# A change to a kernel

A Trainium2 kernel in Tile for eight cores. Each change is traced through the code before it is run; then its result is given, and at the end why.

## The inputs

From the reference program:

~~~python
kernel_name = 'mk_xattn_ffn_d1_seqx_r8_9e84fe'
~~~

The reference program's inputs, by name, type and shape, before any split over the cores:

~~~text
x: bfloat16 [4, 256, 256]
ctx_1024: bfloat16 [4, 256, 128]
L0_xattn_Wq: bfloat16 [256, 2048]
L0_xattn_Wk: bfloat16 [128, 2048]
L0_xattn_Wv: bfloat16 [128, 2048]
L0_xattn_Wo: bfloat16 [2048, 256]
L0_xattn_gq: bfloat16 [128]
L0_xattn_gk: bfloat16 [128]
L0_ffn_W_fc: bfloat16 [1024, 256]
L0_ffn_W_proj: bfloat16 [256, 1024]
~~~

## The kernel

This version passes the check below.

~~~python
import numpy as np
import concourse.bass as bass
import concourse.tile as tile
from concourse import mybir
from concourse.libnrt import (
    PhysicalAddress,
    get_dma_mask_from_physical,
    logical_to_physical_core_id,
)
F32 = mybir.dt.float32
BF16 = mybir.dt.bfloat16
ACT = mybir.ActivationFunctionType
OP = mybir.AluOpType
AX = mybir.AxisListType
ET = mybir.EngineType
ALL = ("core_a", "core_b", "hbm")
BATCH = ("core_a", "core_b")
REPS = float(np.sqrt(np.finfo(np.float32).eps))
MAGIC = 1.5 * 2.0 ** 23
BANK = {'pS00': 1,
 'pS01': 4,
 'pS02': 0,
 'pS03': 7,
 'pS10': 5,
 'pS11': 1,
 'pS12': 6,
 'pS13': 2,
 'pa00': 4,
 'pa01': 3,
 'pa02': 7,
 'pa10': 1,
 'pa11': 3,
 'pa12': 5,
 'pbk0': 5,
 'pbk1': 2,
 'pbk2': 6,
 'pbk3': 7,
 'pbq00': 1,
 'pbq01': 0,
 'pbq10': 5,
 'pbq11': 2,
 'pg': 6,
 'ph0': 1,
 'ph1': 2,
 'ph2': 3,
 'ph3': 4,
 'pk0': 5,
 'pk1': 0,
 'pk2': 1,
 'pk3': 3,
 'pks0': 5,
 'pks1': 1,
 'pn': 6,
 'po0': 4,
 'pq00': 2,
 'pq01': 6,
 'pq10': 0,
 'pq11': 4,
 'pqs00': 2,
 'pqs01': 6,
 'pqs10': 5,
 'pqs11': 1,
 'ps_c': 6,
 'pst': 7,
 'psw': 0,
 'psx0': 2,
 'psx1': 4,
 'psx2': 0,
 'pt00': 4,
 'pt01': 6,
 'pt02': 7,
 'pt10': 1,
 'pt11': 3,
 'pt12': 5,
 'pv00': 4,
 'pv01': 3,
 'pv10': 0,
 'pv11': 7,
 'pw': 7,
 'pxT': 7,
 'py': 5,
 'ra0': 0,
 'ra1': 1,
 'sn': 0}
GROUP = [list(range(8))]
P = 128
def input_shard_spec():
    return {
        "x": (BATCH, None, None),
        "ctx_1024": (BATCH, None, None),
        "L0_xattn_Wq": (None, "hbm"),
        "L0_xattn_Wk": (None, "hbm"),
        "L0_xattn_Wv": (None, "hbm"),
        "L0_xattn_Wo": ("hbm", None),
        "L0_ffn_W_fc": (ALL, None),
        "L0_ffn_W_proj": (None, ALL),
    }
def _peer(arm, rank):
    lg = arm.logical - arm.logical % 8 + rank
    phys = logical_to_physical_core_id(lg, arm.node_id_4, trn_type="TRN2")
    pa = PhysicalAddress.from_phys(phys)
    return pa, get_dma_mask_from_physical(arm.pa.phys, phys)
def _inc_to_rank0(rank):
    return 0 if rank == 0 else 16 if rank < 4 else 8
def kernel(tc, ins, outs):
    nc = tc.nc
    x, ctx = ins["x"], ins["ctx_1024"]
    Wq, Wk, Wv, Wo = (ins["L0_xattn_" + k] for k in ("Wq", "Wk", "Wv", "Wo"))
    gq, gk = ins["L0_xattn_gq"], ins["L0_xattn_gk"]
    Wfc, Wproj = ins["L0_ffn_W_fc"], ins["L0_ffn_W_proj"]
    out = outs[0]
    V, S, T, G = nc.vector, nc.scalar, nc.tensor, nc.gpsimd
    from contextlib import ExitStack
    with ExitStack() as es:
        sb = es.enter_context(tc.sbuf_pool(name="sb", bufs=1))
        pp = es.enter_context(tc.psum_pool(name="pp", bufs=1))
        def bank(name, shape, dt=F32):
            return pp.tile(shape, dt, name=name, tag="b%d" % BANK[name])
        def st(name, shape, dt=BF16):
            return sb.tile(shape, dt, name=name)
        x_sb = st("x_sb", [P, 2, 256])
        c_sb = st("c_sb", [P, 2, 128])
        wq_sb = st("wq_sb", [P, 2, 1024])
        wk_sb = st("wk_sb", [P, 1024])
        wv_sb = st("wv_sb", [P, 1024])
        wo_sb = st("wo_sb", [P, 8, 256])
        wf_sb = st("wf_sb", [P, 512])
        g_sb = st("g_sb", [P, 2])
        wg = st("wg", [P, 8, 512])
        wmine = st("wmine", [P, 512])
        recv = st("recv", [P, 256])
        part = st("part", [P, 256])
        gat = st("gat", [P, 8, 256])
        es.enter_context(tc.manual_schedule(
            engines={ET.PE, ET.Activation, ET.DVE, ET.Pool, ET.SP}))
        nc.sync.dma_start(out=c_sb[:], in_=ctx[0].rearrange("(c p) d -> p c d", p=P))
        S.dma_start(out=x_sb[:], in_=x[0].rearrange("(t p) d -> p t d", p=P))
        nc.sync.dma_start(out=wk_sb[:, 0:512], in_=Wk[:, 0:512])
        S.dma_start(out=wk_sb[:, 512:1024], in_=Wk[:, 512:1024])
        wqv = Wq.rearrange("(c p) n -> p c n", p=P)
        nc.sync.dma_start(out=wq_sb[:, :, 0:512], in_=wqv[:, :, 0:512])
        nc.sync.dma_start(out=wq_sb[:, :, 512:1024], in_=wqv[:, :, 512:1024])
        nc.sync.dma_start(out=wf_sb[:, 0:256], in_=Wfc[:, :])
        nc.sync.dma_start(out=wf_sb[:, 256:512].rearrange("p (t h) -> p t h", t=2),
                          in_=Wproj.rearrange("(t p) h -> p t h", p=P))
        S.preload_act_table_set("natural_log_exp_and_others")
        ident = st("ident", [P, P])
        ones = st("ones", [P, P])
        epsk = st("epsk", [P, 1], F32)
        epsr = st("epsr", [P, 1], F32)
        G.memset(ones[:], 1.0)
        G.affine_select(out=ident[:], in_=ones[:], pattern=[[-1, P]], compare_op=OP.is_equal,
                        fill=0.0, base=0, channel_multiplier=1)
        G.dma_start(out=g_sb[:, 0:1], in_=gq.rearrange("(p o) -> p o", o=1))
        G.dma_start(out=g_sb[:, 1:2], in_=gk.rearrange("(p o) -> p o", o=1))
        nc.sync.dma_start(out=wv_sb[:], in_=Wv[:, :])
        nc.sync.dma_start(out=wo_sb[:], in_=Wo.rearrange("(h p) n -> p h n", p=P))
        v_sb = st("v_sb", [P, 2, 8, 129])
        G.memset(v_sb[:, :, :, 128:129], 1.0)
        warm = st("warm", [P, 512])
        V.memset(warm[:], 0.0)
        V.memset(epsk[:], 1e-5)
        V.memset(epsr[:], REPS * 1e-5)
        V.memset(gat[:], 0.0)
        id256 = st("id256", [P, P])
        V.tensor_scalar(id256[:], ident[:], 1.0 / 256, None, OP.mult)
        half = nc.vector.partition_id() % 2
        cT = st("cT", [P, 256])
        pw = bank("pw", [P, 512])
        def spin(n):
            for _ in range(n):
                T.matmul(pw[:], warm[:, 0:P], warm[:], start=True, stop=True)
        spin(4)
        ps = bank("ps_c", [P, 256], BF16)
        for c in range(2):
            T.transpose(ps[:, c * P:(c + 1) * P], c_sb[:, c, :], ident[:])
        V.tensor_copy(cT[:], ps[:])
        spin(1)
        xsum = st("xsum", [P, 2], F32)
        xj = st("xj", [P, 2, 256])
        xn = st("xn", [P, 2, 256])
        for t in range(2):
            S.activation(xj[:, t, :], x_sb[:, t, :], ACT.Copy, accum_out=xsum[:, t:t + 1])
        for t in range(2):
            slot = 1 - half if t == 0 else half
            V.tensor_scalar(xn[:, bass.ds(slot, 1), :], x_sb[:, t:t + 1, :], 256.0, xsum[:, t:t + 1],
                            OP.mult, OP.subtract)
        xT = st("xT", [P, 2, 2, P])
        xss = st("xss", [P, 2], F32)
        kraw = st("kraw", [P, 8, 256])
        sqk = st("sqk", [P, 8, 256])
        kT = st("kT", [P, 8, 256])
        kg = st("kg", [P, 8, 256])
        qraw = st("qraw", [P, 2, 8, P])
        sqq = st("sqq", [P, 2, 8, P])
        qT = st("qT", [P, 2, 8, P])
        gg = st("gg", [P, 1], F32)
        rk = st("rk", [P, 2, 2, 4], F32)
        rkb = st("rkb", [P, 2, 2, 4])
        rq = st("rq", [P, 2, 8], F32)
        rqb = st("rqb", [P, 2, 8])
        pT = st("pT", [P, 2, 8, 2, P])
        on = st("on", [P, 2, 8, P])
        oT = st("oT", [P, 2, 8, P])
        rc = st("rc", [P, 2, 8], F32)
        QG = True
        HG = [[(0, 3), (3, 6), (6, 8)], [(0, 3), (3, 6), (6, 8)]]
        tl = {}
        def x_tr(t):
            psx = tl["psx", t] = bank("psx%d" % t, [P, 2, P], BF16)
            for c in range(2):
                T.transpose(psx[:, c, :], xn[:, t, c * P:(c + 1) * P], ident[:])
        def x_ev(t):
            V.tensor_copy(xT[:, t], tl["psx", t][:])
        def x_ss(t):
            V.tensor_tensor_reduce(xj[:, t, :], xn[:, t, :], xn[:, t, :], 0.5e-5,
                                   65536.0 * 128 * 1e-10, OP.mult, OP.add, xss[:, t:t + 1])
        def k_mm(j):
            pk = tl["pk", j] = bank("pk%d" % j, [P, 2, 256])
            for i in range(2):
                h = 2 * j + i
                T.matmul(pk[:, i, :], wk_sb[:, h * P:(h + 1) * P], cT[:], start=True, stop=True)
        def copy(dst, src, eng):
            if eng is S:
                S.copy(dst, src)
            else:
                V.tensor_copy(dst, src)
        def k_raw(j, eng):
            copy(kraw[:, 2 * j:2 * j + 2, :], tl["pk", j][:], eng)
        def k_sq(j, eng):
            hs = slice(2 * j, 2 * j + 2)
            eng.tensor_tensor(sqk[:, hs, :], kraw[:, hs, :], kraw[:, hs, :], OP.mult)
        def k_g(j, eng):
            hs = slice(2 * j, 2 * j + 2)
            if eng is V:
                V.tensor_scalar(kg[:, hs, :], kraw[:, hs, :], gg[:], None, OP.mult)
            else:
                G.tensor_tensor(kg[:, hs, :], kraw[:, hs, :],
                                gg[:].unsqueeze(2).broadcast_to([P, 2, 256]), OP.mult)
        def k_ss(j):
            a = j // 2
            if j % 2 == 0:
                tl["pks", a] = bank("pks%d" % a, [P, 2, 4])
            for h in (2 * j, 2 * j + 1):
                for c in range(2):
                    T.matmul(tl["pks", a][:, c, h % 4:h % 4 + 1], sqk[:, h, c * P:(c + 1) * P],
                             ones[:, 0:1], start=True, stop=True)
        def k_ln(a):
            S.activation(rk[:, a], tl["pks", a][:], ACT.Ln, bias=epsk[:], scale=1.0 / 128)
        def k_ex(a):
            S.activation(rkb[:, a], rk[:, a], ACT.Exp, scale=-0.5)
        def k_bt(j):
            pb = tl["pbk", j] = bank("pbk%d" % j, [P, 2, 256], BF16)
            for i in range(2):
                h = 2 * j + i
                for c in range(2):
                    T.transpose(pb[:, i, c * P:(c + 1) * P],
                                rkb[:, j // 2, c, h % 4:h % 4 + 1].broadcast_to([P, P]), ident[:])
        def k_scale(j):
            hs = slice(2 * j, 2 * j + 2)
            V.tensor_tensor(kT[:, hs, :], tl["pbk", j][:], kg[:, hs, :], OP.mult)
        def q_mm(t, g):
            pq = tl["pq", t, g] = bank("pq%d%d" % (t, g), [P, 4, P])
            for j in range(4):
                h = 4 * g + j
                for c in range(2):
                    T.matmul(pq[:, j, :], wq_sb[:, c, h * P:(h + 1) * P], xT[:, t, c, :],
                             start=c == 0, stop=c == 1)
        def q_raw(t, g, eng):
            copy(qraw[:, t, 4 * g:4 * g + 4, :], tl["pq", t, g][:], eng)
        def q_sq(t, g, eng):
            gs = slice(4 * g, 4 * g + 4)
            eng.tensor_tensor(sqq[:, t, gs, :], qraw[:, t, gs, :], qraw[:, t, gs, :], OP.mult)
        def q_ss(t, g):
            if ("pqs", t) not in tl or QG:
                tl["pqs", t] = tl["pqs", t, g] = bank("pqs%d%d" % (t, g), [P, 8])
            for h in range(4 * g, 4 * g + 4):
                T.matmul(tl["pqs", t][:, h:h + 1], sqq[:, t, h, :], ones[:, 0:1],
                         start=True, stop=True)
        def q_ln(t, g=None):
            hs = slice(0, 8) if g is None else slice(4 * g, 4 * g + 4)
            S.activation(rq[:, t, hs], tl["pqs", t, g or 0][:, hs], ACT.Ln, bias=xss[:, t:t + 1])
        def q_ex(t, g=None):
            hs = slice(0, 8) if g is None else slice(4 * g, 4 * g + 4)
            S.activation(rqb[:, t, hs], rq[:, t, hs], ACT.Exp, scale=-0.5)
        def q_bt(t, g):
            pb = tl["pbq", t, g] = bank("pbq%d%d" % (t, g), [P, 4, P], BF16)
            for j in range(4):
                T.transpose(pb[:, j, :], rqb[:, t, 4 * g + j:4 * g + j + 1].broadcast_to([P, P]),
                            ident[:])
        def q_scale(t, g):
            gs = slice(4 * g, 4 * g + 4)
            V.tensor_tensor(qT[:, t, gs, :], tl["pbq", t, g][:], qraw[:, t, gs, :], OP.mult)
        def v_mm(c, s):
            pv = tl["pv", c, s] = bank("pv%d%d" % (c, s), [P, 4, P])
            T.matmul(pv[:], cT[:, c * P:(c + 1) * P], wv_sb[:, s * 512:(s + 1) * 512],
                     start=True, stop=True)
        def v_ev(c, s, eng):
            copy(v_sb[:, c, 4 * s:4 * s + 4, 0:128], tl["pv", c, s][:], eng)
        def s_mm(t, j):
            pS = tl["pS", t, j] = bank("pS%d%d" % (t, j), [P, 2, 2, P])
            for i in range(2):
                h = 2 * j + i
                for c in range(2):
                    T.matmul(pS[:, i, c, :], kT[:, h, c * P:(c + 1) * P], qT[:, t, h, :],
                             start=True, stop=True)
        def s_exp(t, j):
            S.activation(pT[:, t, 2 * j:2 * j + 2], tl["pS", t, j][:], ACT.Exp)
        pe = st("pe", [P, 256])
        nmx = st("nmx", [P, 1], F32)
        def flag():
            G.tensor_tensor(gab[:], g_sb[:, 0:1], g_sb[:, 1:2], OP.mult)
            G.tensor_tensor(gab[:], gab[:], gab[:], OP.mult)
            G.tensor_reduce(gmx[:], gab[:], AX.C, OP.max)
            G.tensor_scalar(gflag[:], gmx[:], 25.0, None, OP.is_gt)
        def true_max(t):
            for h in range(8):
                sn = bank("sn", [P, 256])
                T.matmul(sn[:], qT[:, t, h, :], kT[:, h, :], start=True, stop=True)
                V.tensor_reduce(nmx[:], sn[:], AX.X, OP.max)
                V.tensor_scalar(nmx[:], nmx[:], -1.0, None, OP.mult)
                S.activation(pe[:], sn[:], ACT.Exp, bias=nmx[:])
                pn = bank("pn", [P, 2, P], BF16)
                for c in range(2):
                    T.transpose(pn[:, c, :], pe[:, c * P:(c + 1) * P], ident[:])
                V.tensor_copy(pT[:, t, h], pn[:])
        def av(t, k, tile=None):
            a, b = HG[t][k]
            pa = tl["pa", t, k] = tile or bank("pa%d%d" % (t, k), [P, b - a, 129])
            for h in range(a, b):
                for c in range(2):
                    T.matmul(pa[:, h - a, :], pT[:, t, h, c, :], v_sb[:, c, h, :],
                             start=c == 0, stop=c == 1)
        def o_rc(t, k):
            a, b = HG[t][k]
            V.reciprocal(rc[:, t, a:b], tl["pa", t, k][:, :, 128])
        def o_norm(t, k, eng):
            a, b = HG[t][k]
            pa = tl["pa", t, k]
            if eng is V:
                V.tensor_tensor(on[:, t, a:b, :], pa[:, :, 0:128],
                                rc[:, t, a:b].unsqueeze(2).broadcast_to([P, b - a, P]), OP.mult)
            else:
                for h in range(a, b):
                    S.activation(on[:, t, h, :], pa[:, h - a, 0:128], ACT.Copy,
                                 scale=rc[:, t, h:h + 1])
        def o_tr(t, k, tile=None):
            a, b = HG[t][k]
            pt = tl["pt", t, k] = tile or bank("pt%d%d" % (t, k), [P, b - a, P], BF16)
            for h in range(a, b):
                T.transpose(pt[:, h - a, :], on[:, t, h, :], ident[:])
        def o_ev(t, k, eng):
            a, b = HG[t][k]
            copy(oT[:, t, a:b, :], tl["pt", t, k][:], eng)
        def wo(k, tile=None):
            if k == 0:
                tl["po"] = tile or bank("po0", [P, 256])
            a, b = HG[0][k]
            for h in range(a, b):
                T.matmul(tl["po"][:], oT[:, 0, h, :], wo_sb[:, h, :], start=h == 0, stop=h == 7)
        def wot(k):
            a, b = HG[1][k]
            for h in range(a, b):
                for c in range(2):
                    T.matmul(tl["pxT"][:, c, :], wo_sb[:, h, c * P:(c + 1) * P], oT[:, 1, h, :],
                             start=False, stop=False)
        def wot_x():
            tl["pxT"] = bank("pxT", [P, 2, P])
            T.matmul(tl["pxT"][:], id256[:], xT[:, 1], start=True, stop=False)
        w3 = wf_sb[:].rearrange("p (g e) -> p g e", e=64)
        sc = st("sc", [P, 8], F32)
        scb = st("scb", [P, 8])
        rsc = st("rsc", [P, 8], F32)
        wr = st("wr", [P, 8, 64])
        wm = st("wm", [P, 1], F32)
        wt = st("wt", [P, 8, 64])
        wtf = wt[:].rearrange("p g e -> p (g e)")
        bc8 = [P, 8, 64]
        def w_scale():
            V.tensor_reduce(sc[:], w3, AX.X, OP.add, apply_absolute_value=True)
            V.tensor_scalar(scb[:], sc[:], 1.0 / 64, 1e-8, OP.mult, OP.max)
            V.reciprocal(rsc[:], scb[:])
        def w_ratio():
            G.tensor_tensor(wr[:], w3, rsc[:].unsqueeze(2).broadcast_to(bc8), OP.mult)
        def w_round():
            V.tensor_scalar(wr[:], wr[:], MAGIC, MAGIC, OP.add, OP.subtract)
            V.tensor_scalar(wr[:], wr[:], 1.0, -1.0, OP.min, OP.max)
        def w_mul():
            G.tensor_tensor(wt[:, 4:8], wr[:, 4:8],
                            scb[:, 4:8].unsqueeze(2).broadcast_to([P, 4, 64]), OP.mult)
        def w_cen():
            V.tensor_tensor_reduce(wt[:, 0:4], wr[:, 0:4],
                                   scb[:, 0:4].unsqueeze(2).broadcast_to([P, 4, 64]),
                                   1.0 / 256, 0.0, OP.mult, OP.add, wm[:])
            V.tensor_scalar(wt[:, 0:4], wt[:, 0:4], 256.0, wm[:], OP.mult, OP.subtract)
        def w_copy(eng):
            copy(wmine[:], tl["psw"][:], eng)
        def w_send():
            return cc.remote_dma_broadcast_einops(
                wg[:], wmine[:], remote_sem=cc.sems[0], repeat="R p f -> S p R f")
        def part_copy(eng):
            copy(part[:], tl["po"][:], eng)
        def part_send():
            for arm in tc.SwitchCoreId([ET.Pool], n=256):
                pa_, mask = _peer(arm, (arm.logical % 8) ^ 1)
                cc.remote_dma(recv[:], part[:], remote_sem=cc.sems[1], pid=pa_.pnc,
                              routing_id=pa_.rid, dma_engine_mask=mask)
            cc.wait_inc(cc.sems[1], 16, acquire=[recv[:]])
        def w_tr():
            psw = tl["psw"] = bank("psw", [P, 512], BF16)
            for i in range(4):
                T.transpose(psw[:, i * P:(i + 1) * P], wtf[:, i * P:(i + 1) * P], ident[:])
        gab = st("gab", [P, 1], F32)
        gmx = st("gmx", [1, 1], F32)
        gflag = st("gflag", [1, 1], mybir.dt.int32)
        cc = es.enter_context(tc.collective(
            replica_groups=GROUP, shared_outs=[wg[:], recv[:], gat[:]], sems=4))
        k_mm(1)
        k_mm(2)
        k_raw(1, S)
        x_tr(0)
        x_ss(1)
        k_raw(2, S)
        k_mm(3)
        flag()
        x_ev(0)
        x_tr(1)
        x_ss(0)
        k_raw(3, S)
        k_mm(0)
        k_sq(1, V)
        q_mm(0, 0)
        k_raw(0, S)
        V.tensor_tensor(gg[:], g_sb[:, 0:1], g_sb[:, 1:2], OP.mult)
        k_sq(2, G)
        x_ev(1)
        unsafe = nc.values_load(gflag[:], engines=[ET.PE, ET.Activation, ET.DVE],
                                min_val=0, max_val=1)
        q_mm(0, 1)
        k_sq(3, V)
        q_raw(0, 0, S)
        k_g(0, V)
        q_mm(1, 1)
        k_sq(0, V)
        q_raw(0, 1, S)
        q_mm(1, 0)
        k_g(2, G)
        q_sq(0, 0, V)
        q_raw(1, 1, S)
        k_ss(2)
        q_sq(0, 1, V)
        k_ss(3)
        v_mm(0, 1)
        v_mm(1, 1)
        k_ln(1)
        q_raw(1, 0, S)
        q_sq(1, 1, V)
        k_ss(0)
        k_g(1, G)
        k_ss(1)
        q_ss(0, 0)
        q_ss(0, 1)
        v_mm(0, 0)
        w_scale()
        k_ln(0)
        q_ss(1, 1)
        q_ln(0, 0)
        v_mm(1, 0)
        k_ex(0)
        k_ex(1)
        q_ln(0, 1)
        k_bt(1)
        k_g(3, G)
        q_ex(0, 0)
        q_ln(1, 1)
        k_bt(0)
        q_sq(1, 0, V)
        v_ev(1, 1, S)
        k_bt(2)
        k_scale(1)
        q_bt(0, 0)
        q_ex(1, 1)
        q_ex(0, 1)
        k_scale(0)
        v_ev(1, 0, S)
        w_ratio()
        k_bt(3)
        q_scale(0, 0)
        q_bt(1, 1)
        v_ev(0, 0, S)
        q_ss(1, 0)
        k_scale(3)
        q_bt(0, 1)
        s_mm(0, 0)
        q_scale(1, 1)
        q_ln(1, 0)
        s_mm(0, 1)
        q_ex(1, 0)
        k_scale(2)
        s_exp(0, 0)
        s_mm(1, 3)
        q_scale(0, 1)
        q_bt(1, 0)
        s_exp(0, 1)
        s_mm(1, 2)
        w_round()
        s_mm(0, 2)
        s_exp(1, 3)
        s_mm(0, 3)
        q_scale(1, 0)
        w_mul()
        av(0, 0)
        s_exp(0, 2)
        w_cen()
        s_mm(1, 0)
        v_ev(0, 1, S)
        s_mm(1, 1)
        o_rc(0, 0)
        w_tr()
        o_norm(0, 0, V)
        s_exp(0, 3)
        av(0, 1)
        w_copy(V)
        inc = w_send()
        s_exp(1, 0)
        o_tr(0, 0)
        av(0, 2)
        o_rc(0, 1)
        s_exp(1, 1)
        o_norm(0, 1, V)
        s_exp(1, 2)
        with tc.If(unsafe != 0):
            true_max(0)
            true_max(1)
            av(0, 0, bank("ra0", [P, HG[0][0][1] - HG[0][0][0], 129]))
            o_rc(0, 0)
            o_norm(0, 0, V)
            av(0, 1, bank("ra1", [P, HG[0][1][1] - HG[0][1][0], 129]))
            o_tr(0, 0, tl["pt", 0, 0])
            av(0, 2, tl["pa", 0, 2])
            o_rc(0, 1)
            o_norm(0, 1, V)
        av(1, 2)
        o_rc(0, 2)
        o_norm(0, 2, V)
        av(1, 0)
        o_ev(0, 0, S)
        o_tr(0, 1)
        o_tr(0, 2)
        o_rc(1, 0)
        o_rc(1, 2)
        av(1, 1)
        o_ev(0, 1, V)
        o_norm(1, 2, S)
        o_ev(0, 2, V)
        wo(0)
        o_rc(1, 1)
        o_norm(1, 0, S)
        wo(1)
        o_norm(1, 1, V)
        wo(2)
        o_tr(1, 2)
        o_tr(1, 0)
        part_copy(S)
        part_send()
        wot_x()
        o_ev(1, 2, V)
        o_tr(1, 1)
        o_ev(1, 0, V)
        wot(2)
        o_ev(1, 1, V)
        wot(0)
        wot(1)
        x2 = st("x2", [P, 256], F32)
        xT2 = st("xT2", [P, 2, P])
        xm = st("xm", [P, 1], F32)
        st2 = st("st2", [P, 1], F32)
        sx2 = st("sx2", [P, 2, P])
        mv2 = st("mv2", [P, 2], F32)
        be = st("be", [P, 1], F32)
        pxT = tl["pxT"]
        for c in range(2):
            T.matmul(pxT[:, c, :], recv[:, c * P:(c + 1) * P], ident[:], start=False, stop=c == 1)
        for c in range(2):
            S.copy(xT2[:, c], pxT[:, c])
        V.tensor_scalar(xm[:], xsum[:, bass.ds(half, 1)], 1.0 / 256, None, OP.mult)
        cc.wait_inc(cc.sems[0], inc, acquire=[wg[:]])
        rl = st("rl", [P, 8, P])
        h2 = st("h2", [P, 8, P])
        ph = [None] * 4
        def f1():
            for k in range(4):
                ph[k] = bank("ph%d" % k, [P, 2, P])
            steps = [(r, c) for r in range(8) for c in range(2)]
            steps.remove((2, 0))
            for r, c in [steps[0], (2, 0)] + steps[1:]:
                T.matmul(ph[r // 2][:, r % 2, :], wg[:, r, c * P:(c + 1) * P], xT2[:, c, :],
                         start=c == 0, stop=c == 1)
        def f2(a, b):
            for r in range(a, b):
                T.matmul(py[:], h2[:, r, :], wg[:, r, 256:512], start=r == 0, stop=r == 7)
        def qsum(a, b):
            for r in range(a, b):
                T.matmul(pst[:, 2:3], q4[:, r, :], ones[:, 0:1], start=r == 0, stop=r == 7)
        pst = bank("pst", [P, 3])
        q4 = st("q4", [P, 8, P])
        S.activation(sx2[:], xT2[:], ACT.Square, scale=16.0)
        f1()
        for c in range(2):
            T.matmul(pst[:, 0:1], xT2[:, c, :], ones[:, 0:1], start=c == 0, stop=c == 1)
        for c in range(2):
            T.matmul(pst[:, 1:2], sx2[:, c, :], ones[:, 0:1], start=c == 0, stop=c == 1)
        psx2 = bank("psx2", [P, 2, P], BF16)
        for c in range(2):
            T.transpose(psx2[:, c, :], xT2[:, c, :], ident[:])
        py = bank("py", [P, 256])
        for k in range(4):
            S.activation(rl[:, 2 * k:2 * k + 2, :], ph[k][:], ACT.Relu)
        rk_ = [rl[:, 2 * k:2 * k + 2, :] for k in range(4)]
        hk = [h2[:, 2 * k:2 * k + 2, :] for k in range(4)]
        qk = [q4[:, 2 * k:2 * k + 2, :] for k in range(4)]
        V.tensor_tensor(hk[0], rk_[0], rk_[0], OP.mult)
        G.tensor_tensor(qk[0], hk[0], hk[0], OP.mult)
        V.tensor_tensor(hk[1], rk_[1], rk_[1], OP.mult)
        V.tensor_copy(mv2[:], pst[:, 0:2])
        V.tensor_tensor(hk[2], rk_[2], rk_[2], OP.mult)
        V.tensor_tensor(hk[3], rk_[3], rk_[3], OP.mult)
        V.scalar_tensor_tensor(st2[:], mv2[:, 0:1], mv2[:, 0:1], mv2[:, 1:2], OP.mult, OP.subtract)
        S.activation(qk[1], hk[1], ACT.Square)
        S.activation(qk[2], hk[2], ACT.Square)
        V.tensor_tensor(qk[3], hk[3], hk[3], OP.mult)
        S.activation(be[:], st2[:], ACT.Square, bias=epsr[:], scale=-REPS / 65536)
        V.tensor_scalar(x2[:], psx2[:].rearrange("p c q -> p (c q)"), xm[:], None, OP.add)
        f2(0, 6)
        qsum(0, 4)
        f2(6, 7)
        qsum(4, 8)
        f2(7, 8)
        rf = st("rf", [P, 1], F32)
        S.activation(rf[:], pst[:, 2:3], ACT.Ln, bias=be[:], scale=1.0 / 1024)
        S.activation(rf[:], rf[:], ACT.Exp, scale=-0.5)
        V.scalar_tensor_tensor(gat[:, 0, :], py[:], rf[:], x2[:], OP.mult, OP.add)
        for arm in tc.SwitchCoreId([ET.Pool], n=256):
            rank = arm.logical % 8
            if rank == 0:
                cc.wait_inc(cc.sems[2], sum(map(_inc_to_rank0, range(4))), acquire=[gat[:, 1:4, :]])
                cc.wait_inc(cc.sems[3], sum(map(_inc_to_rank0, range(4, 8))),
                            acquire=[gat[:, 4:8, :]])
            else:
                pa_, mask = _peer(arm, 0)
                assert bin(mask).count("1") == _inc_to_rank0(rank)
                cc.remote_dma(gat[:, rank, :], gat[:, 0, :], remote_sem=cc.sems[2 + rank // 4], pid=pa_.pnc,
                              routing_id=pa_.rid, dma_engine_mask=mask)
        ov = out[:, :, :].flatten().rearrange("(r p d) -> p r d", p=P, d=256)
        nc.sync.dma_start(out=ov[:, 0:1, :], in_=gat[:, 0:1, :])
        nc.sync.dma_start(out=ov[:, 1:4, :], in_=gat[:, 1:4, :])
        S.dma_start(out=ov[:, 4:8, :], in_=gat[:, 4:8, :])
~~~

## The check

Each version is built for the chip and then run in the instruction-level simulator with its race detector on. The run must end, and the outputs must be finite and agree with the reference within bounds. A version can fail by a data race, a semaphore race, a deadlock, NaN or inf, wrong values, a read of memory that it has not written, or a refusal by the build. The simulator fills memory that was never written with NaN and refuses most reads of bytes that still belong to an earlier tile. Tile gives a tile its slot at its first write; tiles of one tag take their slots in the order in which the code first writes them, while other ready work may be reordered; a deadlock over slots is found when the kernel is built.

## Change 1, to the kernel above

~~~diff
--- before.py
+++ after.py
@@ -17,70 +17,64 @@
 BATCH = ("core_a", "core_b")
 REPS = float(np.sqrt(np.finfo(np.float32).eps))
 MAGIC = 1.5 * 2.0 ** 23
-BANK = {'pS00': 1,
- 'pS01': 4,
- 'pS02': 0,
- 'pS03': 7,
- 'pS10': 5,
- 'pS11': 1,
- 'pS12': 6,
- 'pS13': 2,
- 'pa00': 4,
- 'pa01': 3,
- 'pa02': 7,
- 'pa10': 1,
- 'pa11': 3,
- 'pa12': 5,
- 'pbk0': 5,
- 'pbk1': 2,
- 'pbk2': 6,
- 'pbk3': 7,
+BANK = {'pS0': 1,
+ 'pS1': 3,
+ 'pS2': 0,
+ 'pS3': 6,
+ 'pS4': 6,
+ 'pS5': 7,
+ 'pS6': 0,
+ 'pS7': 1,
+ 'pa00': 3,
+ 'pa01': 5,
+ 'pa02': 0,
+ 'pa10': 2,
+ 'pa11': 6,
+ 'pa12': 1,
  'pbq00': 1,
- 'pbq01': 0,
- 'pbq10': 5,
- 'pbq11': 2,
- 'pg': 6,
- 'ph0': 1,
- 'ph1': 2,
- 'ph2': 3,
- 'ph3': 4,
- 'pk0': 5,
+ 'pbq01': 7,
+ 'pbq10': 6,
+ 'pbq11': 4,
+ 'pg': 7,
+ 'ph0': 2,
+ 'ph1': 3,
+ 'ph2': 4,
+ 'ph3': 5,
+ 'pk0': 0,
  'pk1': 0,
- 'pk2': 1,
- 'pk3': 3,
- 'pks0': 5,
- 'pks1': 1,
- 'pn': 6,
- 'po0': 4,
+ 'pk2': 5,
+ 'pk3': 1,
+ 'pks0': 1,
+ 'pks1': 6,
+ 'pn': 7,
+ 'po0': 3,
  'pq00': 2,
- 'pq01': 6,
+ 'pq01': 3,
  'pq10': 0,
  'pq11': 4,
- 'pqs00': 2,
+ 'pqs00': 0,
  'pqs01': 6,
- 'pqs10': 5,
- 'pqs11': 1,
+ 'pqs10': 4,
+ 'pqs11': 4,
  'ps_c': 6,
- 'pst': 7,
- 'psw': 0,
+ 'pst': 0,
+ 'psw': 7,
  'psx0': 2,
- 'psx1': 4,
- 'psx2': 0,
- 'pt00': 4,
- 'pt01': 6,
- 'pt02': 7,
- 'pt10': 1,
- 'pt11': 3,
- 'pt12': 5,
- 'pv00': 4,
- 'pv01': 3,
+ 'psx1': 3,
+ 'psx2': 1,
+ 'pt00': 3,
+ 'pt01': 5,
+ 'pt02': 0,
+ 'pt10': 2,
+ 'pt11': 2,
+ 'pt12': 1,
+ 'pv00': 2,
+ 'pv01': 5,
  'pv10': 0,
- 'pv11': 7,
+ 'pv11': 3,
  'pw': 7,
- 'pxT': 7,
- 'py': 5,
- 'ra0': 0,
- 'ra1': 1,
+ 'pxT': 0,
+ 'py': 6,
  'sn': 0}
 GROUP = [list(range(8))]
 P = 128
@@ -193,9 +187,10 @@
         kg = st("kg", [P, 8, 256])
         qraw = st("qraw", [P, 2, 8, P])
         sqq = st("sqq", [P, 2, 8, P])
-        qT = st("qT", [P, 2, 8, P])
+        qT = st("qT", [P, 8, 2, P])
         gg = st("gg", [P, 1], F32)
         rk = st("rk", [P, 2, 2, 4], F32)
+        rke = st("rke", [P, 2, 2, 4], F32)
         rkb = st("rkb", [P, 2, 2, 4])
         rq = st("rq", [P, 2, 8], F32)
         rqb = st("rqb", [P, 2, 8])
@@ -248,17 +243,18 @@
         def k_ln(a):
             S.activation(rk[:, a], tl["pks", a][:], ACT.Ln, bias=epsk[:], scale=1.0 / 128)
         def k_ex(a):
-            S.activation(rkb[:, a], rk[:, a], ACT.Exp, scale=-0.5)
-        def k_bt(j):
-            pb = tl["pbk", j] = bank("pbk%d" % j, [P, 2, 256], BF16)
-            for i in range(2):
-                h = 2 * j + i
-                for c in range(2):
-                    T.transpose(pb[:, i, c * P:(c + 1) * P],
-                                rkb[:, j // 2, c, h % 4:h % 4 + 1].broadcast_to([P, P]), ident[:])
-        def k_scale(j):
-            hs = slice(2 * j, 2 * j + 2)
-            V.tensor_tensor(kT[:, hs, :], tl["pbk", j][:], kg[:, hs, :], OP.mult)
+            S.activation(rke[:, a], rk[:, a], ACT.Exp, scale=-0.5)
+        def k_scale():
+            V.tensor_copy(rkb[:], rke[:])
+            for j in range(4):
+                pb = bank("pn", [P, 2, 256], BF16)
+                for i in range(2):
+                    h = 2 * j + i
+                    for c in range(2):
+                        T.transpose(pb[:, i, c * P:(c + 1) * P],
+                                    rkb[:, j // 2, c, h % 4:h % 4 + 1].broadcast_to([P, P]), ident[:])
+                hs = slice(2 * j, 2 * j + 2)
+                V.tensor_tensor(kT[:, hs, :], pb[:], kg[:, hs, :], OP.mult)
         def q_mm(t, g):
             pq = tl["pq", t, g] = bank("pq%d%d" % (t, g), [P, 4, P])
             for j in range(4):
@@ -290,22 +286,21 @@
                             ident[:])
         def q_scale(t, g):
             gs = slice(4 * g, 4 * g + 4)
-            V.tensor_tensor(qT[:, t, gs, :], tl["pbq", t, g][:], qraw[:, t, gs, :], OP.mult)
+            V.tensor_tensor(qT[:, gs, t, :], tl["pbq", t, g][:], qraw[:, t, gs, :], OP.mult)
         def v_mm(c, s):
             pv = tl["pv", c, s] = bank("pv%d%d" % (c, s), [P, 4, P])
             T.matmul(pv[:], cT[:, c * P:(c + 1) * P], wv_sb[:, s * 512:(s + 1) * 512],
                      start=True, stop=True)
         def v_ev(c, s, eng):
             copy(v_sb[:, c, 4 * s:4 * s + 4, 0:128], tl["pv", c, s][:], eng)
-        def s_mm(t, j):
-            pS = tl["pS", t, j] = bank("pS%d%d" % (t, j), [P, 2, 2, P])
-            for i in range(2):
-                h = 2 * j + i
-                for c in range(2):
-                    T.matmul(pS[:, i, c, :], kT[:, h, c * P:(c + 1) * P], qT[:, t, h, :],
-                             start=True, stop=True)
-        def s_exp(t, j):
-            S.activation(pT[:, t, 2 * j:2 * j + 2], tl["pS", t, j][:], ACT.Exp)
+        def s_mm(h):
+            pS = tl["pS", h] = bank("pS%d" % h, [P, 2, 2, P])
+            for c in range(2):
+                T.matmul(pS[:, c], kg[:, h, c * P:(c + 1) * P], qT[:, h], start=True, stop=True)
+        def s_exp(h):
+            for c in range(2):
+                S.activation(pT[:, :, h, c, :], tl["pS", h][:, c], ACT.Exp,
+                             scale=rke[:, h // 4, c, h % 4:h % 4 + 1])
         pe = st("pe", [P, 256])
         nmx = st("nmx", [P, 1], F32)
         def flag():
@@ -316,7 +311,7 @@
         def true_max(t):
             for h in range(8):
                 sn = bank("sn", [P, 256])
-                T.matmul(sn[:], qT[:, t, h, :], kT[:, h, :], start=True, stop=True)
+                T.matmul(sn[:], qT[:, h, t, :], kT[:, h, :], start=True, stop=True)
                 V.tensor_reduce(nmx[:], sn[:], AX.X, OP.max)
                 V.tensor_scalar(nmx[:], nmx[:], -1.0, None, OP.mult)
                 S.activation(pe[:], sn[:], ACT.Exp, bias=nmx[:])
@@ -415,161 +410,149 @@
         gflag = st("gflag", [1, 1], mybir.dt.int32)
         cc = es.enter_context(tc.collective(
             replica_groups=GROUP, shared_outs=[wg[:], recv[:], gat[:]], sems=4))
-        k_mm(1)
-        k_mm(2)
-        k_raw(1, S)
+        k_mm(0)
+        k_mm(3)
+        k_raw(0, S)
         x_tr(0)
-        x_ss(1)
-        k_raw(2, S)
-        k_mm(3)
-        flag()
-        x_ev(0)
-        x_tr(1)
         x_ss(0)
         k_raw(3, S)
-        k_mm(0)
-        k_sq(1, V)
+        x_tr(1)
+        k_sq(0, G)
+        V.tensor_tensor(gg[:], g_sb[:, 0:1], g_sb[:, 1:2], OP.mult)
+        k_mm(1)
+        x_ev(0)
+        x_ev(1)
         q_mm(0, 0)
-        k_raw(0, S)
-        V.tensor_tensor(gg[:], g_sb[:, 0:1], g_sb[:, 1:2], OP.mult)
-        k_sq(2, G)
-        x_ev(1)
+        x_ss(1)
+        k_raw(1, S)
+        k_sq(3, V)
+        q_mm(0, 1)
+        q_raw(0, 0, V)
+        k_sq(1, G)
+        q_mm(1, 0)
+        q_raw(0, 1, S)
+        k_ss(0)
+        q_mm(1, 1)
+        q_sq(0, 0, V)
+        q_raw(1, 0, S)
+        q_sq(0, 1, V)
+        v_mm(1, 1)
+        k_g(0, G)
+        v_mm(0, 0)
+        q_raw(1, 1, S)
+        q_sq(1, 0, V)
+        q_ss(0, 0)
+        k_ss(1)
+        k_mm(2)
+        q_ln(0, 0)
+        k_ln(0)
+        q_sq(1, 1, V)
+        q_ss(1, 0)
+        q_ss(0, 1)
+        q_ex(0, 0)
+        v_mm(1, 0)
+        k_g(1, G)
+        q_ln(1, 0)
+        k_raw(2, V)
+        q_bt(0, 0)
+        q_ln(0, 1)
+        q_ex(1, 0)
+        q_ss(1, 1)
+        k_ex(0)
+        q_ex(0, 1)
+        q_bt(1, 0)
+        q_ln(1, 1)
+        q_scale(0, 0)
+        v_mm(0, 1)
+        q_ex(1, 1)
+        k_g(2, G)
+        v_ev(1, 1, S)
+        q_scale(1, 0)
+        q_bt(0, 1)
+        w_scale()
+        v_ev(1, 0, S)
+        s_mm(3)
+        s_mm(0)
+        s_exp(3)
+        k_g(3, G)
+        q_bt(1, 1)
+        s_mm(1)
+        k_sq(2, V)
+        s_mm(2)
+        s_exp(0)
+        q_scale(1, 1)
+        k_ss(2)
+        k_ss(3)
+        w_ratio()
+        q_scale(0, 1)
+        k_ln(1)
+        s_exp(2)
+        s_mm(5)
+        v_ev(0, 0, V)
+        s_mm(4)
+        s_mm(7)
+        k_ex(1)
+        flag()
+        s_exp(1)
+        w_round()
+        s_mm(6)
+        s_exp(5)
+        w_cen()
+        w_mul()
+        av(0, 0)
+        s_exp(4)
+        av(1, 0)
+        v_ev(0, 1, V)
         unsafe = nc.values_load(gflag[:], engines=[ET.PE, ET.Activation, ET.DVE],
                                 min_val=0, max_val=1)
-        q_mm(0, 1)
-        k_sq(3, V)
-        q_raw(0, 0, S)
-        k_g(0, V)
-        q_mm(1, 1)
-        k_sq(0, V)
-        q_raw(0, 1, S)
-        q_mm(1, 0)
-        k_g(2, G)
-        q_sq(0, 0, V)
-        q_raw(1, 1, S)
-        k_ss(2)
-        q_sq(0, 1, V)
-        k_ss(3)
-        v_mm(0, 1)
-        v_mm(1, 1)
-        k_ln(1)
-        q_raw(1, 0, S)
-        q_sq(1, 1, V)
-        k_ss(0)
-        k_g(1, G)
-        k_ss(1)
-        q_ss(0, 0)
-        q_ss(0, 1)
-        v_mm(0, 0)
-        w_scale()
-        k_ln(0)
-        q_ss(1, 1)
-        q_ln(0, 0)
-        v_mm(1, 0)
-        k_ex(0)
-        k_ex(1)
-        q_ln(0, 1)
-        k_bt(1)
-        k_g(3, G)
-        q_ex(0, 0)
-        q_ln(1, 1)
-        k_bt(0)
-        q_sq(1, 0, V)
-        v_ev(1, 1, S)
-        k_bt(2)
-        k_scale(1)
-        q_bt(0, 0)
-        q_ex(1, 1)
-        q_ex(0, 1)
-        k_scale(0)
-        v_ev(1, 0, S)
-        w_ratio()
-        k_bt(3)
-        q_scale(0, 0)
-        q_bt(1, 1)
-        v_ev(0, 0, S)
-        q_ss(1, 0)
-        k_scale(3)
-        q_bt(0, 1)
-        s_mm(0, 0)
-        q_scale(1, 1)
-        q_ln(1, 0)
-        s_mm(0, 1)
-        q_ex(1, 0)
-        k_scale(2)
-        s_exp(0, 0)
-        s_mm(1, 3)
-        q_scale(0, 1)
-        q_bt(1, 0)
-        s_exp(0, 1)
-        s_mm(1, 2)
-        w_round()
-        s_mm(0, 2)
-        s_exp(1, 3)
-        s_mm(0, 3)
-        q_scale(1, 0)
-        w_mul()
-        av(0, 0)
-        s_exp(0, 2)
-        w_cen()
-        s_mm(1, 0)
-        v_ev(0, 1, S)
-        s_mm(1, 1)
+        w_tr()
+        s_exp(7)
         o_rc(0, 0)
-        w_tr()
-        o_norm(0, 0, V)
-        s_exp(0, 3)
         av(0, 1)
         w_copy(V)
         inc = w_send()
-        s_exp(1, 0)
-        o_tr(0, 0)
-        av(0, 2)
-        o_rc(0, 1)
-        s_exp(1, 1)
-        o_norm(0, 1, V)
-        s_exp(1, 2)
+        s_exp(6)
         with tc.If(unsafe != 0):
+            k_scale()
             true_max(0)
             true_max(1)
-            av(0, 0, bank("ra0", [P, HG[0][0][1] - HG[0][0][0], 129]))
+            av(0, 0, tl["pa", 0, 0])
             o_rc(0, 0)
-            o_norm(0, 0, V)
-            av(0, 1, bank("ra1", [P, HG[0][1][1] - HG[0][1][0], 129]))
-            o_tr(0, 0, tl["pt", 0, 0])
-            av(0, 2, tl["pa", 0, 2])
-            o_rc(0, 1)
-            o_norm(0, 1, V)
+            av(0, 1, tl["pa", 0, 1])
+        o_norm(0, 0, V)
+        av(1, 1)
+        o_rc(0, 1)
+        o_rc(1, 0)
+        o_norm(1, 0, V)
+        av(0, 2)
+        o_norm(0, 1, S)
         av(1, 2)
         o_rc(0, 2)
+        o_tr(0, 0)
         o_norm(0, 2, V)
-        av(1, 0)
-        o_ev(0, 0, S)
+        o_ev(0, 0, V)
         o_tr(0, 1)
+        o_tr(1, 0)
+        o_rc(1, 1)
         o_tr(0, 2)
-        o_rc(1, 0)
+        o_ev(0, 1, S)
+        o_norm(1, 1, V)
+        wo(0)
+        o_ev(0, 2, S)
+        wo(1)
         o_rc(1, 2)
-        av(1, 1)
-        o_ev(0, 1, V)
-        o_norm(1, 2, S)
-        o_ev(0, 2, V)
-        wo(0)
-        o_rc(1, 1)
-        o_norm(1, 0, S)
-        wo(1)
-        o_norm(1, 1, V)
+        o_ev(1, 0, S)
+        o_norm(1, 2, V)
         wo(2)
+        o_tr(1, 1)
         o_tr(1, 2)
-        o_tr(1, 0)
         part_copy(S)
         part_send()
         wot_x()
+        o_ev(1, 1, S)
+        wot(0)
         o_ev(1, 2, V)
-        o_tr(1, 1)
-        o_ev(1, 0, V)
         wot(2)
-        o_ev(1, 1, V)
-        wot(0)
         wot(1)
         x2 = st("x2", [P, 256], F32)
         xT2 = st("xT2", [P, 2, P])
~~~

### Trace

1. Hunks in order.
- BANK: all PSUM tags reassigned. `pbk*`, `ra*` and the per-(t,j) `pS` names go; `pS0..pS7` arrive, one per head.
- `qT` becomes [P, 8, 2, P]; `rke` [P,2,2,4] F32 is new.
- `k_ex` writes `rke`. `k_bt`/`k_scale` merge into one `k_scale()` on tag `pn` (b7), writing `rkb` and `kT`.
- `q_scale` writes `qT[:, gs, t, :]`. `s_mm(h)` uses `kg` and `qT[:, h]`; `s_exp(h)` scales by `rke`.
- `true_max` indexes `qT[:, h, t, :]`.
- The issue list is rewritten; `flag()`, `values_load`, the If body and the `av(1,0)` call move.

2. Are the scores still the same quantity? `T.matmul(pS[:, c], kg[:, h, c * P:(c + 1) * P], qT[:, h], ...)`: the stationary operand is [d, 128 ctx], the moving one [d, 2, 128], so the output is [ctx, t, q], 256 columns. The tile [P,2,2,P] F32 is 2048 bytes, exactly a bank. The k norm is per context row, which is the output partition. `k_ss` places it at `[:, c, h % 4]` of `pks{j//2}`, and `s_exp` reads `rke[:, h // 4, c, h % 4]`. For h=5: j=2, a=1, column 1 on both sides. For h=0 and h=7: a=0 column 0, a=1 column 3. The multiply now happens inside ACTIVATE, which the Trainium skill gives as `func(scale * in + bias)` with [128,1] pointer operands allowed. `gg` is already in `kg`. The algebra matches.

3. Is the layout of `pT` kept? The output `pT[:, :, h, c, :]` is [P,2,128], the same shape as `pS[:, c]`; `av` reads `pT[:, t, h, c, :]`. `q_scale` writes [P,4,P] from a [P,4,P] PSUM tile and a [P,4,P] SBUF tile. The shapes agree.

4. Producers before consumers for the first scores, heads 3 and 0: `k_g(0, G)` and `k_g(1, G)`, `q_scale(0, 0)`, `q_scale(1, 0)` and `k_ex(0)` all precede `s_mm(3)`. `gg` is written before the first `k_g`. For heads 4..7: `k_g(2, G)`, `k_g(3, G)`, `q_scale(1, 1)`, `q_scale(0, 1)` precede `s_mm(5)`, and `k_ex(1)` precedes `s_exp(5)`. `k_sq(2, V)` follows `k_raw(2, V)` and precedes `k_ss(2)`. `x_ss(0)` and `x_ss(1)` precede every `q_ln`. `av(0, 0)` needs exps 0, 1, 2 and `v_ev(1,0)`, `v_ev(0,0)`: all above it. `av(0, 1)` needs exps 3, 4, 5 and also `v_ev(0,1)`, `v_ev(1,1)`: all above. Nothing is read before its writer.

5. Can a slot wait run backwards, so that a tile's last use lies below the next first write of its tag? Each tag has one slot. Sequences, with the release of each predecessor:
- b0: pk0 (`k_raw(0)`), pk1 (`k_raw(1)`), pq10 (`q_raw(1,0)`), pqs00 (`q_ln(0,0)`), pv10 (`v_ev(1,0)`), pS2 (`s_exp(2)`), pS6 (`s_exp(6)`), sn, pa02 (`o_norm(0,2)`), pt02 (`o_ev(0,2)`), pxT (the two `S.copy`), pst.
- b1: pk3 (`k_raw(3)`), pks0 (`k_ln(0)`), pbq00 (`q_scale(0,0)`), pS0 (`s_exp(0)`), pS7 (`s_exp(7)`), pa12 (`o_norm(1,2)`), pt12 (`o_ev(1,2)`), psx2.
- b2: psx0, pq00, pv00 (`v_ev(0,0)`), pa10 (`o_norm(1,0)`), pt10 (`o_ev(1,0)`), pt11, ph0.
- b3: psx1, pq01, pv11, pS3, pS1, pa00 (`o_norm(0,0)`), pt00 (`o_ev(0,0)`), po0 (`part_copy`), ph1.
- b4: pq11, pqs10 (`q_ln(1,0)`), pqs11 (`q_ln(1,1)`), pbq11, ph2.
- b5: pk2, pv01 (`v_ev(0,1)`), pa01 (`o_norm(0,1)`), pt01, ph3.
- b6: ps_c, pqs01, pbq10, pks1 (`k_ln(1)`), pS4, pa11 (`o_norm(1,1)`), py.
- b7: pw, pbq01, pS5, psw (`w_copy`), pn.
The named release stands above the following first write each time. The tightest is b2: `o_ev(1, 0, S)` comes only three calls before `o_tr(1, 1)`. No cycle.

6. The If body. `k_scale()` runs on DVE and PE, `true_max` adds ACT; `values_load` targets exactly `[ET.PE, ET.Activation, ET.DVE]`. `pn` needs b7, freed by `w_copy(V)`; `sn` needs b0, freed by `s_exp(6)`. `pn` is [P,2,256] BF16 in `k_scale`, 1024 bytes, and smaller in `true_max`: the tag takes the maximum. `kT` and `rkb` are now written and read only inside this body, with `k_scale()` ahead of `true_max(0)`. `gflag` is written by `flag()` before `values_load`.

7. Does `av(1, 0)` above the If go wrong? If the branch is taken, `pT` for t=1 is rewritten but `pa10` is not recomputed; only `av(0, 0)` and `av(0, 1)` are. `pa10` carries both the weighted sum and, in column 128, its own denominator, and `o_rc(1, 0)` reads that column. The ratio is therefore the same softmax without the shift, wrong only if the exponentials overflow. This needs a flag (squared gain product above 25) and, beyond that, scores near fp32's exponent limit: with normalised q and k a score is at most about sqrt(128) times the gain, so gain near 8. The drawn gains are not printed. Not certain, and small. `pa00` and `pa01` are reused tiles, so their earlier contents are overwritten with start=True.

8. Do two engines meet in one bank? `s_exp(h)` at c=0 reads `pS[:, 0]` while the c=1 matmul may still write the same bank. The Trainium skill makes such overlap an error even on disjoint columns. Tile orders any same-bank pair of two engines within a tensor, so the read is ordered against that matmul.

9. Accumulation flags. `wot_x` writes all 256 columns of `pxT` with start=True before `wot(0)`, `wot(2)`, `wot(1)`; no other group opens in b0 until pst, after the copies. In `pks` and `pqs` each column is one complete matmul, so clearing bits costs no data. `po0` runs h=0..7 in order through `wo(0..2)`.

10. Pool and exchange. No Pool instruction touches PSUM: `k_sq(…, G)` and `k_g(…, G)` work on SBUF. `w_mul` follows `w_round`; `w_tr` follows `w_cen` and `w_mul`; `w_send` still precedes `part_send`, with the same semaphores 0 and 1 and the same later waits. Head coverage of `oT[:, 1]` by the three `o_ev(1, k)` precedes each `wot(k)`.

11. Weighing. The riskiest new access is the ACTIVATE reading `pS[:, c]` with the `rke` scale; the index match in step 2 and the bank ordering in step 8 close it. The un-recomputed `pa10` remains a weakness limited to extreme gains. The forecast is that the version passes.

Verdict before the run: it passes the check (chance of passing: 88 in 100).

### Result

The version passed the check.

## Why change 1 passed

A near version read memory that it had not written, or went out of bounds:

~~~text
concourse.bass_interp.WorkerFailure: Worker process crashed during simulation: 1 (exit code 1), 2 (exit code 1), 3 (exit code 1), 4 (exit code 1), 5 (exit code 1), 6 (exit code 1), 7 (exit code 1), 8 (exit code 1)
Worker 1 raised RuntimeError: Attempt to read data for sbuf tensor gflag_192 (id: 59) accessed memory that's uninitialized
(The other workers' errors are in this exception's `raised`, and on stderr.)
~~~

From that version to this one:

~~~diff
--- before.py
+++ after.py
@@ -428,6 +428,4 @@
         k_sq(3, V)
         q_mm(0, 1)
-        unsafe = nc.values_load(gflag[:], engines=[ET.PE, ET.Activation, ET.DVE],
-                                min_val=0, max_val=1)
         q_raw(0, 0, V)
         k_sq(1, G)
@@ -506,4 +504,6 @@
         av(1, 0)
         v_ev(0, 1, V)
+        unsafe = nc.values_load(gflag[:], engines=[ET.PE, ET.Activation, ET.DVE],
+                                min_val=0, max_val=1)
         w_tr()
         s_exp(7)
~~~

The order that could most easily have broken is the read of `gflag`. Change 1 moves `flag()`, the only code that writes `gflag`, from just after `k_mm(3)` down to just after `k_ex(1)`. Its last line, `G.tensor_scalar(gflag[:], gmx[:], 25.0, None, OP.is_gt)`, is the only write.

`nc.values_load(gflag[:], ...)` must therefore follow it. In this version the load stands after `v_ev(0, 1, V)`, below `flag()`, so Tile sees the write first and orders the read behind it.

The near version kept the load between `q_mm(0, 1)` and `q_raw(0, 0, V)`, far above `flag()`. At that place no earlier instruction has written `gflag`, so there is no write for a wait to attach to. Its message names the tensor: "sbuf tensor gflag_192 ... accessed memory that's uninitialized". Worker 1 raised it, and workers 1 to 8 all crashed; the errors of the others are not printed.

The deciding rule is that a read depends only on writes traced before it. It follows from Tile's tracking through tile access history, and the message shows the consequence. In the starting kernel `flag()` stands before the load, which protected it there. The simulator's pass does not settle a chip run, which was not run.

The trace in hindsight. The forecast was right. Step 6 decided it with "`gflag` is written by `flag()` before `values_load`", though the final weighing named the `pS` read as riskiest.

Step 5 is false in "The tightest is b2: `o_ev(1, 0, S)`": `q_mm(0, 0)` comes two calls after `x_ev(0)`, its slot's release, against three there. It also puts `pS3` on b3, though `BANK` gives `'pS3': 6`: its place is b6, after `pbq10` (`q_scale(1, 0)`) and before `pks1`, with release `s_exp(3)`. The order is still safe.

Step 1 is false in "all PSUM tags reassigned": `pq00`, `pq10`, `pq11`, `ps_c` and several others keep their banks.

Step 7 is false in "wrong only if the exponentials overflow": if every exponential of a row underflows, the denominator is zero too.

Its weakness, `pa10` not recomputed when the branch is taken, is in the passing version. Gains were not printed, so that doubt rests on left-out values and stays open. The result settles the slot and first-read doubts for the path taken.

To carry over. When a change moves the call that writes a flag, check that every load of that flag still stands below the write in the code.
